# A change to a kernel

A Trainium2 kernel in raw Bass. Each change is traced through the code before it is run; then its result is given, and at the end why.

## The inputs

The reference program's inputs, by name, type and shape:

~~~text
x: float32 [16, 128, 256]
ctx_2048: float32 [16, 128, 256]
L0_attn_weight: float32 [2, 256]
L0_attn_bias: float32 [256]
L0_attn_decay_value: float32 [2, 1]
L0_xattn_decay: float32 [1, 16, 1]
L0_ffn_ln1_w: float32 [256]
L0_ffn_ln2_w: float32 [256]
L0_ffn_wq: float32 [256, 2048]
L0_ffn_wk: float32 [256, 2048]
L0_ffn_wv: float32 [256, 2048]
L0_ffn_wo: float32 [2048, 256]
L0_ffn_gate_w: float32 [16, 256]
L0_ffn_eg_w: float32 [16, 176, 256]
L0_ffn_eu_w: float32 [16, 176, 256]
L0_ffn_ed_w: float32 [16, 256, 176]
L0_ffn_sg_w: float32 [352, 256]
L0_ffn_su_w: float32 [352, 256]
L0_ffn_sd_w: float32 [256, 352]
~~~

## The kernel

This version passes the check below. Parts that the changes do not touch are left out, as marked.

~~~python
from contextlib import ExitStack
import concourse.bass as bass
from concourse import mybir
F32 = mybir.dt.float32
F32R = mybir.dt.float32r
ALU = mybir.AluOpType
ACT = mybir.ActivationFunctionType
P = 128
B, S, D = 16, 128, 256
NT = B * S // P
G = 4
TG = NT // G
N = TG * P
KD = D // P
H, HD = 16, 128
PAIRS = H // 2
STEPS = 2 * G
# ... lines 18 to 23 stand in the diff
WSPLIT = WT - P
SELP = 64
LN_EPS = 1e-5
# ... lines 27 to 30 left out
assert NT == B and H % 2 == 0 and CT == JB * BODIES and KD == 2
PRODUCTS = ((0, 0), (0, 1), (1, 0))
def decoder_layer(nc, x, xT, ctxT, bands, ident_in, mask_in, aw, bias, decay, columns, w_att, gateT, w_moe, out):
    with ExitStack() as ctx:
        def sb(name, shape, dt=F32, at=ctx):
            return at.enter_context(nc.sbuf_tensor(name, shape, dt))
        def sem(name):
            return ctx.enter_context(nc.semaphore(name))
        bank = [ctx.enter_context(nc.psum_tensor(f"bank{n}", [P, N], F32)) for n in range(8)]
        xs = sb("xs", [P, NT, D])
        x2 = sb("x2", [P, NT, D])
        xn = sb("xn", [P, NT, D])
        hT = [sb("hT_hi", [P, KD, NT * P], F32R), sb("hT_lo", [P, KD, NT * P], F32R)]
# ... lines 44 to 47 left out
        stats = sb("stats", [P, NT, 6])
        mv = sb("mv", [P, NT, 2])
        var = sb("var", [P, G, 2 * TG])
        std = sb("std", [P, G, 2 * TG])
# ... lines 52 to 57 stand in the diff
        w_qk = [sb("w_qk_hi", [P, 2, 2, KD, HD], F32R), sb("w_qk_lo", [P, 2, 2, KD, HD], F32R)]
        w_v = [sb("w_v_hi", [P, KD, 2 * HD], F32R), sb("w_v_lo", [P, KD, 2 * HD], F32R)]
        w_o = [sb("w_o_hi", [P, 2, D], F32R), sb("w_o_lo", [P, 2, D], F32R)]
        raw_m = sb("raw_m", [P, JB, WT])
        with ExitStack() as first:
            xT_sb = sb("xT_sb", [P, KD, NT * P], at=first)
            ctx_sb = sb("ctx_sb", [P, KD, NT * P], at=first)
            run_sb = sb("run_sb", [P, KD, NT * P], at=first)
            band = sb("band", [P, KD, D], at=first)
            pow0 = sb("pow0", [P, KD, D], at=first)
            pow1 = sb("pow1", [P, KD, D], at=first)
            wsum = sb("wsum", [P, KD, D], at=first)
            w1_row = sb("w1_row", [P, D], at=first)
            bias_row = sb("bias_row", [P, D], at=first)
            dv = sb("dv", [P, 2], at=first)
        with ExitStack() as second:
            v_sb = sb("v_sb", [P, NT, 2 * HD], at=second)
            qT = sb("qT", [P, N], at=second)
            kT = sb("kT", [P, N], at=second)
            pT = sb("pT", [P, N], at=second)
            oT = [sb("oT_hi", [P, G + 1, N], F32R, second), sb("oT_lo", [P, G + 1, N], F32R, second)]
            prob = sb("prob", [P, TG, S], at=second)
            rowmax = sb("rowmax", [P, TG], at=second)
# ... lines 81 to 107 stand in the diff
        ld_xT, ld_x, ld_ctx = (sems(*(f"{n}{g}" for g in range(G))) for n in ("ld_xT", "ld_x", "ld_ctx"))
        ld_qk = sems("ld_qk0", "ld_qk1")
        stored = sem("stored")
# ... lines 111 to 114 left out
        xn_ready, xn_T, h_hi, h_lo = sems("xn_ready", "xn_T", "h_hi", "h_lo")
        q_done, k_done, s_done, pt_done, o_done, v_done, wo_done = sems(
            "q_done", "k_done", "s_done", "pt_done", "o_done", "v_done", "wo_done")
        q_sbuf, k_sbuf, pt_sbuf, v_sbuf, o_hi, o_lo = sems("q_sbuf", "k_sbuf", "pt_sbuf", "v_sbuf", "o_hi", "o_lo")
        masked, nbias_ready, exp_done, rinv_ready, prob_ready, wo_added = sems(
# ... lines 120 to 122 left out
        squared, gate_split, zeroed, logit_done, centred, lexp_done, cw_ready, cw_T, cwT_ready, x_outer = sems(
            "squared", "gate_split", "zeroed", "logit_done", "centred", "lexp_done", "cw_ready", "cw_T", "cwT_ready", "x_outer")
        wm_hi_ready, wm_ready, g_done, u_done, c_done, d_done = sems(
            "wm_hi_ready", "wm_ready", "g_done", "u_done", "c_done", "d_done")
        silu_ready, gated_ready, hid_ready, hh_hi, hh_lo, acc_added, final_ready = sems(
            "silu_ready", "gated_ready", "hid_ready", "hh_hi", "hh_lo", "acc_added", "final_ready")
        def group_of(n):
            return slice(n * N, (n + 1) * N)
        def cols(n, w=P):
            return slice(n * w, (n + 1) * w)
# ... lines 133 to 141 left out
        LAST = PAIRS * STEPS
# ... lines 143 to 150 left out
        def _(sp):
            def load_group(dst, src, signal, g):
                sp.dma_start(dst[:, :, group_of(g)], src.rearrange("(c p) t -> p c t", p=P)[:, :, group_of(g)]).then_inc(signal[g], 16)
            load_group(ctx_sb, ctxT, ld_ctx, 0)
            load_group(xT_sb, xT, ld_xT, 0)
            sp.dma_start(band[:], bands).then_inc(ld_small, 16)
            sp.dma_start(w1_row[:], row_bcast(aw[1], D)).then_inc(ld_small, 16)
            sp.dma_start(dv[:], row_bcast(decay, 2)).then_inc(ld_small, 16)
            sp.dma_start(vec[:], columns).then_inc(ld_small, 16)
            sp.dma_start(bias_row[:], row_bcast(bias, D)).then_inc(ld_small, 16)
            sp.dma_start(ident[:], ident_in).then_inc(ld_small, 16)
            sp.dma_start(mask[:], mask_in).then_inc(ld_small, 16)
            for g in range(G):
                sp.dma_start(xs[:, tiles(g), :], x.rearrange("t p d -> p t d")[:, tiles(g), :]).then_inc(ld_x[g], 16)
# ... lines 165 to 167 left out
            def load_qk(pair, head):
                sp.dma_start(raw_qk[:, head], w_att[pair, :, cols(head, 2 * KD * HD)].rearrange(
                    "p (a c n) -> p a c n", a=2, c=KD)).then_inc(ld_qk[head], 16)
            def load_v(pair):
                sp.dma_start(raw_v[:], w_att[pair, :, cols(2, 2 * KD * HD)].rearrange(
                    "p (c n) -> p c n", c=KD)).then_inc(ld_v, 16)
            def load_o(pair):
                sp.dma_start(raw_o[:], w_att[pair, :, cols(3, 2 * D)].rearrange(
                    "p (a n) -> p a n", a=2)).then_inc(ld_o, 16)
            load_qk(0, 0)
            load_v(0)
# ... lines 179 to 185 stand in the diff
                load_v(i + 1)
                sp.wait_ge(qk_ready[1], i + 1)
# ... lines 188 to 196 stand in the diff
                sp.wait_ge(final_ready, TG * (g + 1))
                sp.dma_start(out.rearrange("t p d -> p t d")[:, tiles(g), :], xn[:, tiles(g), :]).then_inc(stored, 16)
            sp.wait_ge(stored, 16 * G)
        @block.tensor
        def _(pe):
            def split_matmul(out_ap, pairs, first=True, last=True, **kw):
                n, total = 0, len(pairs) * len(PRODUCTS)
                for stat, mov in pairs:
                    for a, b in PRODUCTS:
                        mm = nc.tensor.matmul(out_ap, stat(a), mov(b), start=first and n == 0,
                                              stop=last and n == total - 1, **kw)
                        n += 1
                return mm
            def attend_decay(g):
                pe.wait_ge(ld_xT[g], 16)
                for t in range(TG * g, TG * (g + 1)):
                    for c in range(KD):
                        mm = nc.tensor.matmul(bank[t // 2][:, cols(t % 2, D)], xT_sb[:, c, cols(t)], wsum[:, c, :],
                                              start=c == 0, stop=c == KD - 1)
                    if t % 2:
                        mm.then_inc(xw_done, 1)
            def turn_sums(g):
                pe.wait_ge(run_ready, g + 1)
                for t in range(TG * g, TG * (g + 1)):
                    if t % 2 == 0:
                        pe.wait_ge(x_added, t // 2 + 1)
                    for c in range(KD):
                        mm = nc.tensor.transpose(bank[t // 2][:, D * (t % 2) + P * c:D * (t % 2) + P * (c + 1)],
                                                 run_sb[:, c, cols(t)], ident[:])
                    if t % 2:
                        mm.then_inc(run_T, 1)
            def turn_normed(g, c, ps):
                for b in range(TG):
                    mm = nc.tensor.transpose(ps[:, cols(b)], xn[:, TG * g + b, cols(c)], ident[:])
                mm.then_inc(xn_T, 1)
# ... lines 232 to 243 left out
            def project(j, which, ps, chunks=range(KD)):
                head, g = j // G, j % G
                for c in chunks:
                    mm = split_matmul(ps[:], [(lambda a: w_qk[a][:, head, which, c, :],
                                               lambda b: hT[b][:, c, group_of(g)])], first=c == 0, last=c == KD - 1)
                return mm
            def weighted_values(n, j):
                head, g = j // G, j % G
                pe.wait_ge(pt_sbuf, n + 1)
                for b in range(TG):
                    mm = nc.tensor.matmul(O_PS[:, cols(b)], v_sb[:, TG * g + b, cols(head)], pT[:, cols(b)],
                                          start=True, stop=True)
                mm.then_inc(o_done, 1)
            def transpose_probs(n):
                pe.wait_ge(prob_ready, n + 1)
                for b in range(TG):
                    mm = nc.tensor.transpose(PT_PS[:, cols(b)], prob[:, b, :], ident[:])
                mm.then_inc(pt_done, 1)
            def values(i, g, first):
                for half in range(2):
                    if g:
                        pe.wait_ge(v_sbuf, 2 * G * i + 2 * (g - 1) + half + 1)
                    elif not first:
                        pe.wait_ge(wo_added, 2 * G * i - 2 + half + 1)
                    for b in range(2):
                        t = TG * g + 2 * half + b
                        mm = split_matmul(VO_PS[half][:, cols(b, D)],
                                          [(lambda a, c=c: hT[a][:, c, cols(t)], lambda m, c=c: w_v[m][:, c, :])
                                           for c in range(KD)])
                    mm.then_inc(v_done, 1)
            def project_out(pair, g):
                pe.wait_ge(o_lo, STEPS * pair + G + g + 1)
                for half in range(2):
                    if g:
                        pe.wait_ge(wo_added, 2 * G * pair + 2 * (g - 1) + half + 1)
                    else:
                        pe.wait_ge(v_sbuf, 2 * G * pair + 2 * (G - 1) + half + 1)
                    for b in range(2):
                        t = 2 * half + b
                        mm = split_matmul(VO_PS[half][:, cols(b, D)],
                                          [(lambda a, h=h: oT[a][:, G if h else g, cols(t)], lambda w, h=h: w_o[w][:, h, :])
                                           for h in range(2)])
                    mm.then_inc(wo_done, 1)
            def attention_step(i, j, first):
# ... lines 288 to 290 left out
                if first and j < G:
                    pe.wait_ge(h_lo, KD * (j + 1))
# ... lines 293 to 299 left out
                project(j, 0, Q_PS, [1]).then_inc(q_done, 1)
                if not first or j >= 1:
                    pe.wait_ge(k_sbuf, n)
                project(j, 1, K_PS).then_inc(k_done, 1)
# ... lines 304 to 309 left out
                if j >= 6:
                    if j == 6:
                        pe.wait_ge(o_ready, i + 1)
                    project_out(i, j - 6)
# ... lines 314 to 317 left out
                for b in range(TG):
                    mm = nc.tensor.matmul(S_PS[:, cols(b)], qT[:, cols(b)], kT[:, cols(b)], start=True, stop=True)
                mm.then_inc(s_done, 1)
            for g in range(G):
                turn_input(g)
# ... lines 323 to 364 stand in the diff
                    for b in range(2):
# ... lines 366 to 417 stand in the diff
            copy, square = ACT.Copy, ACT.Square
            def square_context(g):
                act.wait_ge(ld_ctx[g], 16)
                nc.scalar.activation(ctx_sb[:, :, group_of(g)], ctx_sb[:, :, group_of(g)], square).then_inc(ctx_sq, 1)
# ... lines 422 to 424 left out
            def affine(dst, g, at, ready, count, done):
                act.wait_ge(ready, count)
                for b in range(TG):
                    ins = nc.scalar.activation(dst[:, TG * g + b, :], xs[:, TG * g + b, :], ACT.Identity,
                                               bias=shift[:, g, at + b:at + b + 1], scale=rstd[:, g, at + b:at + b + 1])
                    ins.then_inc(done, 1)
            def high(norm, g, c, ps):
                act.wait_ge(xn_T, norm * G * KD + KD * g + c + 1)
                nc.scalar.activation(hT[0][:, c, group_of(g)], ps[:], copy, scale=lnw[:, norm, c:c + 1]).then_inc(h_hi, 1)
            def weights_high(loaded, value, raw, parts):
                act.wait_ge(loaded, value)
                nc.scalar.activation(parts[0], raw, copy).then_inc(w_hi_ready, 1)
# ... lines 437 to 453 left out
            def exponentials(n):
                act.wait_ge(nbias_ready, n + 1)
                for b in range(TG):
# ... lines 457 to 463 stand in the diff
                act.wait_ge(q_done, n + 1)
                nc.scalar.activation(qT[:], Q_PS[:], copy).then_inc(q_sbuf, 1)
                if j == 0:
                    if not first:
                        act.wait_ge(k_done, n)
                    weights_high(ld_qk[1], 16 * i + 16, *qk_parts(1))
                if j == 2:
# ... lines 471 to 480 stand in the diff
                        act.wait_ge(v_done, 2 * G * i + 2 * (j - 1) + half + 1)
# ... lines 482 to 491 stand in the diff
                    t = TG * g + b
                    ins = nc.scalar.activation(xn[:, t, :], xs[:, t, :], square, accum_out=mv[:, t, 0:1])
                ins.then_inc(squared, 1)
            def stream_root(g):
                square_root(2 * G + g + 1, g, TG)
            def exponentials_of_logits(g):
                act.wait_ge(centred, g + 1)
                nc.scalar.activation(logit[:, tiles(g), :], logit[:, tiles(g), :], ACT.Exp).then_inc(lexp_done, 1)
            def weight_rows(g):
                act.wait_ge(cw_T, g + 1)
# ... lines 502 to 526 stand in the diff
                if not first or s >= 2:
                    act.wait_ge(gated_ready, n - 1)
# ... lines 529 to 539 stand in the diff
                square_root(3 * G + g + 1, g, TG)
# ... lines 541 to 564 stand in the diff
        @block.gpsimd
        def _(pool):
            def weights_low(value, raw, parts, ready):
                pool.wait_ge(w_hi_ready, value)
                nc.gpsimd.tensor_tensor(parts[1], raw, parts[0].bitcast(F32), ALU.subtract).then_inc(ready, 1)
# ... lines 570 to 577 left out
            def second_layernorm(g):
                pool.wait_ge(ln2_ready, g + 1)
                for b in range(TG):
                    t = TG * g + b
                    nc.gpsimd.tensor_scalar(x2[:, t, :], xs[:, t, :], mv[:, t, 0:1], rstd[:, g, b:b + 1],
                                            ALU.subtract, ALU.mult).then_inc(x2_ready, 1)
# ... lines 584 to 590 left out
            weights_low(2, *v_parts(), v_ready)
            second_layernorm(0)
            def normalise(n):
# ... lines 594 to 600 stand in the diff
                if j == 0:
# ... lines 602 to 636 stand in the diff
        @block.vector
        def _(dve):
            chain = [0]
# ... lines 640 to 677 left out
            def shifts(g, at, done):
                nc.vector.scalar_tensor_tensor(shift[:, g, at:at + TG], mv[:, tiles(g), 0], -1.0,
                                               rstd[:, g, at:at + TG], ALU.mult, ALU.mult).then_inc(done, 1)
# ... lines 681 to 706 left out
            def low(norm, g, c, ps):
                dve.wait_ge(h_hi, norm * G * KD + KD * g + c + 1)
                nc.vector.scalar_tensor_tensor(hT[1][:, c, group_of(g)], ps[:], lnw[:, norm, c:c + 1],
                                               hT[0][:, c, group_of(g)].bitcast(F32), ALU.mult, ALU.subtract).then_inc(h_lo, 1)
# ... lines 711 to 736 left out
            def split_outputs(n, j):
# ... lines 738 to 741 left out
                nc.vector.tensor_tensor(oT[1][:, slot, :], O_PS[:], oT[0][:, slot, :].bitcast(F32),
                                        ALU.subtract).then_inc(o_lo, 1)
# ... lines 744 to 746 left out
            def add_outputs(pair, g, first=False):
                for half in range(2):
                    if first:
                        dve.wait_ge(x_copied, 2 * g + half + 1)
                    dve.wait_ge(wo_done, 2 * G * pair + 2 * g + half + 1)
                    nc.vector.tensor_tensor(xs[:, tiles(g, half), :], pair_of(VO_PS[half]), xs[:, tiles(g, half), :],
                                            ALU.add).then_inc(wo_added, 1)
            def attention_step(i, j, first):
                n = STEPS * i + j
                if not first or j >= 2:
                    copy_probs(n - 2)
                if not first or j >= 1:
                    row_bias(n - 1)
                if not first or j >= 2:
                    split_outputs(n - 2, (j - 2) % STEPS)
                if not first or j >= 1:
                    inverse_sum(n - 1)
                dve.wait_ge(k_done, n + 1)
                nc.vector.tensor_copy(kT[:], K_PS[:]).then_inc(k_sbuf, 1)
                if j < 2 and not first:
                    add_outputs(i - 1, j + 2)
                if j >= 6:
                    add_outputs(i, j - 6, first)
# ... lines 770 to 790 stand in the diff
                ts = tiles(g)
                dve.wait_ge(lexp_done, g + 1)
                link(nc.vector.tensor_reduce(lsum[:, ts], logit[:, ts, :], mybir.AxisListType.X, ALU.add))
                link(nc.vector.reciprocal(lsum[:, ts], lsum[:, ts]))
                link(nc.vector.tensor_tensor(logit[:, ts, :], logit[:, ts, :], per_tile(lsum[:, ts]), ALU.mult))
                for t in range(TG * g, TG * (g + 1)):
                    ins = nc.vector.max(best[:, t, :], logit[:, t, :])
                link(ins)
                link(nc.vector.memset(best[:, ts, TOPK:8], -1.0))
                for t in range(TG * g, TG * (g + 1)):
                    ins = nc.vector.match_replace(rest[:, t, :], best[:, t, :], logit[:, t, :], 0.0)
                link(ins)
                link(nc.vector.tensor_tensor(cw[:, ts, :], logit[:, ts, :], rest[:, ts, :], ALU.subtract))
                link(nc.vector.tensor_reduce(csum[:, ts], cw[:, ts, :], mybir.AxisListType.X, ALU.add))
                link(nc.vector.reciprocal(csum[:, ts], csum[:, ts]))
                link(nc.vector.tensor_tensor(cw[:, ts, :], cw[:, ts, :], per_tile(csum[:, ts]), ALU.mult))
                link(nc.vector.tensor_copy(cw_hi[:, ts, :], cw[:, ts, :]))
                dve.wait_ge(zeroed, 1)
                nc.vector.tensor_copy(cw_rows[:, ts, 0:E], cw_hi[:, ts, :].bitcast(F32))
# ... lines 810 to 834 stand in the diff
                dve.wait_ge(d_done, count)
                for half in range(2):
                    ins = nc.vector.tensor_tensor(xs[:, tiles(g, half), :], pair_of(ACC_PS[half]), xs[:, tiles(g, half), :], ALU.add)
                ins.then_inc(acc_added, 1)
            def expert_step(i, s, first):
                g, j, par = s // JB, s % JB, s % 2
                n = MSTEPS * i + s
                dve.wait_ge(silu_ready, n + 1)
                dve.wait_ge(u_done, n + 1)
                nc.vector.tensor_tensor(gated[:, par, :], U_PS[par][:], silu[:, par, :], ALU.mult).then_inc(gated_ready, 1)
                dve.wait_ge(gated_ready, n + 1)
                dve.wait_ge(c_done, n + 1)
                nc.vector.tensor_tensor(hid[:, par, :], CW_PS[:], gated[:, par, :], ALU.mult).then_inc(hid_ready, 1)
                if j == 0 and (not first or g >= 1):
                    add_group(n, (g - 1) % G, 2 * g if first else None)
                dve.wait_ge(hh_hi, n + 1)
                nc.vector.tensor_tensor(hh[1][:, par, :], hid[:, par, :], hh[0][:, par, :].bitcast(F32),
                                        ALU.subtract).then_inc(hh_lo, 1)
            def last_moments(g):
                dve.wait_ge(acc_added, G * (BODIES - 1) + g + 1)
                moments(g)
                nc.vector.tensor_scalar(var[:, g, 0:TG], mv[:, tiles(g), 1], LN_EPS, None, ALU.add).then_inc(var_ready, 1)
            def last_layernorm(g):
                invert(g, TG, 3 * G + g + 1)
                for b in range(TG):
                    t = TG * g + b
                    nc.vector.tensor_scalar(xn[:, t, :], xs[:, t, :], mv[:, t, 0:1], rstd[:, g, b:b + 1],
                                            ALU.subtract, ALU.mult).then_inc(final_ready, 1)
# ... lines 863 to 879 stand in the diff
                    expert_step(i, s, False)
            for s in range(MSTEPS):
                expert_step(BODIES - 1, s, False)
                if s >= JB and s % JB == 1:
                    last_moments(s // JB - 1)
                if s >= JB and s % JB == 3:
                    last_layernorm(s // JB - 1)
# ... lines 887 to 891 left out
def kernel(**inputs):
# ... lines 893 to 922 left out
    low = expert < E
# ... lines 924 to 946 left out
~~~

## The check

Each version is built for the chip and then run in the instruction-level simulator with its race detector on. The run must end, and the outputs must be finite and agree with the reference within bounds. A version can fail by a data race, a semaphore race, a deadlock, NaN or inf, wrong values, a read of memory that it has not written, or a refusal by the build. The simulator fills memory that was never written with NaN and refuses most reads of bytes that still belong to an earlier tile. The race detector takes semaphore waits and drains, with what follows from them, as order. Queue order serves between TensorE's matmuls and transposes, except in the row-tile case below; on another engine it does not order a compute instruction's write after an earlier compute instruction's read, whatever the distance. It also counts as data races, when nothing orders them, two engines on one PSUM bank and 32-partition quadrant, reads included; two matmuls from different row tiles of one tiling mode into one bank and quadrant; and two Pool instructions in which different Q7 cores both read or both write the same 16 partitions, the cores being counted from each operand's start partition. A wait on an engine's compute instruction covers its earlier compute instructions. Most reads of SBUF or PSUM bytes last written under another tensor's name are refused, padding included.

## Change 1, to the kernel above

~~~diff
--- before.py
+++ after.py
@@ -18,6 +18,7 @@
 E, TOPK, I, SI = 16, 6, 176, 352
 CT = -(-(E * I + SI) // P)
 JB = 5
+JB_EARLY = 3
 BODIES = CT // JB
 MSTEPS = G * JB
 WT = 2 * KD * P + D + P
@@ -52,6 +53,8 @@
         rstd = sb("rstd", [P, G, 2 * TG])
         shift = sb("shift", [P, G, 2 * TG])
         pause = sb("pause", [P, 1])
+        gate_raw = sb("gate_raw", [P, KD, E])
+        gate_w = [sb("gate_hi", [P, KD, E], F32R), sb("gate_lo", [P, KD, E], F32R)]
         raw_qk = sb("raw_qk", [P, 2, 2, KD, HD])
         raw_v = sb("raw_v", [P, KD, 2 * HD])
         raw_o = sb("raw_o", [P, 2, D])
@@ -81,27 +84,27 @@
             nbias = sb("nbias", [P, TG], at=second)
             rowsum = sb("rowsum", [P, TG], at=second)
             rinv = sb("rinv", [P, TG], at=second)
+            early = second.enter_context(ExitStack())
+            wm = [[sb(f"wm_{part}{j}", [P, w], F32R, early) for j in range(JB_EARLY)] for part, w in (("hi", WT), ("lo", WSPLIT))]
+            logit = sb("logit", [P, NT, E], at=early)
+            lmax = sb("lmax", [P, NT], at=early)
+            lsum = sb("lsum", [P, NT], at=early)
+            csum = sb("csum", [P, NT], at=early)
+            best = sb("best", [P, NT, 8], at=early)
+            rest = sb("rest", [P, NT, E], at=early)
+            cw = sb("cw", [P, NT, E], at=early)
+            cw_hi = sb("cw_hi", [P, NT, E], F32R, early)
+            cw_rows = sb("cw_rows", [P, NT, SELP], at=early)
+            cwT = sb("cwT", [SELP, NT * P], F32R, early)
         with ExitStack() as third:
-            wm = [sb("wm_hi", [P, JB, WT], F32R, third), sb("wm_lo", [P, JB, WSPLIT], F32R, third)]
-            gate_raw = sb("gate_raw", [P, KD, E], at=third)
-            gate_w = [sb("gate_hi", [P, KD, E], F32R, third), sb("gate_lo", [P, KD, E], F32R, third)]
-            logit = sb("logit", [P, NT, E], at=third)
-            lmax = sb("lmax", [P, NT], at=third)
-            lsum = sb("lsum", [P, NT], at=third)
-            csum = sb("csum", [P, NT], at=third)
-            best = sb("best", [P, NT, 8], at=third)
-            rest = sb("rest", [P, NT, E], at=third)
-            cw = sb("cw", [P, NT, E], at=third)
-            cw_hi = sb("cw_hi", [P, NT, E], F32R, third)
-            cw_rows = sb("cw_rows", [P, NT, SELP], at=third)
-            cwT = sb("cwT", [SELP, NT * P], F32R, third)
+            for part, w in enumerate((WT, WSPLIT)):
+                wm[part] += [sb(f"wm_{('hi', 'lo')[part]}{j}", [P, w], F32R, third) for j in range(JB_EARLY, JB)]
             silu = sb("silu", [P, 2, N], at=third)
             gated = sb("gated", [P, 2, N], at=third)
             hid = sb("hid", [P, 2, N], at=third)
             hh = [sb("hh_hi", [P, 2, N], F32R, third), sb("hh_lo", [P, 2, N], F32R, third)]
         Q_PS, K_PS, VO_PS, S_PS, PT_PS, O_PS = bank[0], bank[1], bank[2:4], bank[4], bank[5], bank[6]
-        Q_K_PS = (Q_PS, K_PS)
-        G_PS, U_PS, CW_PS, ACC_PS, R_PS = bank[0:2], bank[2:4], bank[4], bank[5:7], bank[7]
+        G_PS, ACC_PS, U_PS, CW_PS, R_PS = bank[0:2], bank[2:4], bank[4:6], bank[6], bank[7]
         def sems(*names):
             return [sem(n) for n in names]
         ld_small, ld_v, ld_o, ld_moe, ld_gate = sems("ld_small", "ld_v", "ld_o", "ld_moe", "ld_gate")
@@ -179,7 +182,8 @@
             load_qk(0, 1)
             load_o(0)
             sp.dma_start(raw_m[:], w_moe[0]).then_inc(ld_moe, 16)
-            with sp.Fori(0, PAIRS) as i:
+            sp.dma_start(gate_raw[:], gateT).then_inc(ld_gate, 16)
+            with sp.Fori(0, PAIRS - 1) as i:
                 sp.wait_ge(qk_ready[0], i + 1)
                 load_qk(i + 1, 0)
                 sp.wait_ge(v_ready, i + 1)
@@ -188,9 +192,7 @@
                 load_qk(i + 1, 1)
                 sp.wait_ge(o_ready, i + 1)
                 load_o(i + 1)
-            sp.wait_ge(wo_added, 2 * G * PAIRS)
-            sp.dma_start(gate_raw[:], gateT).then_inc(ld_gate, 16)
-            with sp.Fori(1, BODIES + 1) as i:
+            with sp.Fori(1, BODIES) as i:
                 sp.wait_ge(wm_ready, i * JB)
                 sp.dma_start(raw_m[:], w_moe[i]).then_inc(ld_moe, 16)
             for g in range(G):
@@ -323,42 +325,28 @@
             pe.wait_ge(h_lo, KD * G)
             for j in range(STEPS):
                 attention_step(0, j, True)
-            with pe.Fori(1, PAIRS) as i:
+            with pe.Fori(1, PAIRS - 1) as i:
                 for j in range(STEPS):
                     attention_step(i, j, False)
-            weighted_values(LAST - 2, STEPS - 2)
-            transpose_probs(LAST - 1)
-            project_out(PAIRS - 1, 2)
-            weighted_values(LAST - 1, STEPS - 1)
-            def turn_stream(g, banks, free):
+            def turn_stream(g, c, ps, free=None):
                 pe.wait_ge(xn_ready, NT + TG * (g + 1))
-                for c in range(KD):
-                    if free is not None:
-                        pe.wait_ge(*free(c))
-                    turn_normed(g, c, banks[c])
-            def logits(g, ps):
+                if free is not None:
+                    pe.wait_ge(*free)
+                turn_normed(g, c, ps)
+            def logits(g):
                 pe.wait_ge(h_lo, KD * (G + g + 1))
                 if g == 0:
                     pe.wait_ge(gate_split, 2)
                 for b in range(TG):
                     t = TG * g + b
-                    mm = split_matmul(ps[:, cols(b, E)], [(lambda a, c=c: hT[a][:, c, cols(t)],
+                    mm = split_matmul(R_PS[:, cols(b, E)], [(lambda a, c=c: hT[a][:, c, cols(t)],
                                                            lambda m, c=c: gate_w[m][:, c, :]) for c in range(KD)])
                 mm.then_inc(logit_done, 1)
             def turn_weights(g):
                 pe.wait_ge(cw_ready, g + 1)
-                if g:
-                    pe.wait_ge(cwT_ready, g)
                 for b in range(TG):
                     mm = nc.tensor.transpose(R_PS[0:SELP, cols(b)], cw_rows[:, TG * g + b, :], ident[:])
                 mm.then_inc(cw_T, 1)
-            turn_stream(0, Q_K_PS, None)
-            project_out(PAIRS - 1, 3)
-            logits(0, R_PS)
-            turn_stream(1, Q_K_PS, lambda c: (h_lo, KD * G + c + 1))
-            pe.wait_ge(wo_added, 2 * G * PAIRS)
-            logits(1, U_PS[1])
-            turn_weights(0)
             def down(n, j, par):
                 pe.wait_ge(hh_lo, n + 1)
                 for half in range(2):
@@ -366,52 +354,77 @@
                         t = 2 * half + b
                         mm = split_matmul(ACC_PS[half][:, cols(b, D)],
                                           [(lambda a: hh[a][:, par, cols(t)],
-                                            lambda m: wm[m][:, j, 2 * KD * P:2 * KD * P + D])],
+                                            lambda m: wm[m][j][:, 2 * KD * P:2 * KD * P + D])],
                                           first=j == 0 and b == 0, last=j == JB - 1, skip_group_check=True)
                 mm.then_inc(d_done, 1)
-            def expert_step(i, s, first):
+            def gate(i, s, first):
                 g, j, par = s // JB, s % JB, s % 2
-                n = MSTEPS * i + s
                 if g == 0:
                     pe.wait_ge(wm_ready, JB * i + j + 1)
                 if not first or s >= 2:
-                    pe.wait_ge(silu_ready, n - 1)
-                elif s == 1:
-                    pe.wait_ge(h_lo, KD * (G + 2))
-                split_matmul(G_PS[par][:], [(lambda a, c=c: wm[a][:, j, cols(c)],
+                    pe.wait_ge(silu_ready, MSTEPS * i + s - 1)
+                split_matmul(G_PS[par][:], [(lambda a, c=c: wm[a][j][:, cols(c)],
                                              lambda m, c=c: hT[m][:, c, group_of(g)]) for c in range(KD)]).then_inc(g_done, 1)
+            def up(i, s, first):
+                g, j, par = s // JB, s % JB, s % 2
                 if not first or s >= 2:
-                    pe.wait_ge(gated_ready, n - 1)
-                elif s == 1:
-                    pe.wait_ge(centred, 2)
-                split_matmul(U_PS[par][:], [(lambda a, c=c: wm[a][:, j, cols(KD + c)],
+                    pe.wait_ge(gated_ready, MSTEPS * i + s - 1)
+                split_matmul(U_PS[par][:], [(lambda a, c=c: wm[a][j][:, cols(KD + c)],
                                              lambda m, c=c: hT[m][:, c, group_of(g)]) for c in range(KD)]).then_inc(u_done, 1)
+            def weigh(i, s, first):
+                g, j, par = s // JB, s % JB, s % 2
+                n = MSTEPS * i + s
                 if first and j == 0:
                     pe.wait_ge(cwT_ready, g + 1)
                 if not first or s >= 1:
                     pe.wait_ge(hid_ready, n)
-                nc.tensor.matmul(CW_PS[:], wm[0][0:SELP, j, WSPLIT:WT], cwT[:, group_of(g)],
+                nc.tensor.matmul(CW_PS[:], wm[0][j][0:SELP, WSPLIT:WT], cwT[:, group_of(g)],
                                  start=True, stop=True).then_inc(c_done, 1)
                 if not first or s >= 1:
                     if j == 1 and (not first or g >= 1):
                         pe.wait_ge(acc_added, G * i + g)
                     down(n - 1, (j - 1) % JB, 1 - par)
+            for j in range(STEPS):
+                attention_step(PAIRS - 1, j, False)
+            turn_stream(0, 0, R_PS)
+            turn_stream(0, 1, Q_PS)
+            weighted_values(LAST - 2, STEPS - 2)
+            project_out(PAIRS - 1, 2)
+            transpose_probs(LAST - 1)
+            logits(0)
+            weighted_values(LAST - 1, STEPS - 1)
+            gate(0, 0, True)
+            project_out(PAIRS - 1, 3)
+            up(0, 0, True)
+            gate(0, 1, True)
+            turn_weights(0)
+            up(0, 1, True)
+            turn_stream(1, 0, R_PS, (cwT_ready, 1))
+            pe.wait_ge(wo_added, 2 * G * PAIRS)
             for s in range(MSTEPS):
-                expert_step(0, s, True)
                 g, j = s // JB, s % JB
-                if s == 0:
-                    turn_weights(1)
-                if g < 2 and j == 2:
-                    turn_stream(g + 2, (R_PS, R_PS), lambda c: (h_lo, KD * (G + g + 2) + 1) if c else (cwT_ready, g + 2))
-                if g < 2 and j == 3:
-                    logits(g + 2, R_PS)
-                if 1 <= g < 3 and j == 0:
-                    turn_weights(g + 1)
+                if s >= 2:
+                    gate(0, s, True)
+                    up(0, s, True)
+                if g + 1 < G:
+                    if j == 0 and g:
+                        turn_stream(g + 1, 0, R_PS, (cwT_ready, g + 1))
+                    if j == 1:
+                        turn_stream(g + 1, 1, R_PS, (h_lo, KD * (G + g + 1) + 1))
+                    if j == 2:
+                        logits(g + 1)
+                    if j == 4:
+                        turn_weights(g + 1)
+                weigh(0, s, True)
             with pe.Fori(1, BODIES - 1) as i:
                 for s in range(MSTEPS):
-                    expert_step(i, s, False)
+                    gate(i, s, False)
+                    up(i, s, False)
+                    weigh(i, s, False)
             for s in range(MSTEPS):
-                expert_step(BODIES - 1, s, False)
+                gate(BODIES - 1, s, False)
+                up(BODIES - 1, s, False)
+                weigh(BODIES - 1, s, False)
             down(MLAST - 1, JB - 1, 1)
         @block.scalar
         def _(act):
@@ -457,7 +470,7 @@
                     ins = nc.scalar.activation(prob[:, b, :], prob[:, b, :], ACT.Exp, bias=nbias[:, b:b + 1],
                                                scale=SCALE, accum_out=rowsum[:, b:b + 1])
                 ins.then_inc(exp_done, 1)
-            def attention_step(i, j, first):
+            def attention_step(i, j, first, last=False):
                 n = STEPS * i + j
                 if not first or j >= 1:
                     exponentials(n - 1)
@@ -471,10 +484,10 @@
                     if not first:
                         act.wait_ge(wo_done, 2 * G * i)
                     weights_high(ld_o, 16 * i + 16, *o_parts())
-                if j == 4:
+                if j == 4 and not last:
                     act.wait_ge(k_done, n)
                     weights_high(ld_qk[0], 16 * i + 32, *qk_parts(0))
-                if j == 5:
+                if j == 5 and not last:
                     weights_high(ld_v, 16 * i + 32, *v_parts())
                 if 1 <= j <= G:
                     for half in range(2):
@@ -482,10 +495,9 @@
                         nc.scalar.activation(v_sb[:, tiles(j - 1, half), :], pair_of(VO_PS[half]), copy).then_inc(v_sbuf, 1)
             for j in range(STEPS):
                 attention_step(0, j, True)
-            with act.Fori(1, PAIRS) as i:
+            with act.Fori(1, PAIRS - 1) as i:
                 for j in range(STEPS):
                     attention_step(i, j, False)
-            exponentials(LAST - 1)
             def sum_squares(g):
                 act.wait_ge(wo_added, 2 * G * (PAIRS - 1) + 2 * (g + 1))
                 for b in range(TG):
@@ -502,25 +514,25 @@
                 nc.scalar.activation(cwT[:, group_of(g)], R_PS[0:SELP, :], copy).then_inc(cwT_ready, 1)
             def expert_weights_high(body, j):
                 act.wait_ge(ld_moe, body * 16 + 16)
-                nc.scalar.activation(wm[0][:, j, :], raw_m[:, j, :], copy).then_inc(wm_hi_ready, 1)
+                nc.scalar.activation(wm[0][j][:], raw_m[:, j, :], copy).then_inc(wm_hi_ready, 1)
+            for j in range(STEPS):
+                attention_step(PAIRS - 1, j, False, last=True)
+                if j == 3:
+                    act.wait_ge(ld_gate, 16)
+                    nc.scalar.activation(gate_w[0][:], gate_raw[:], copy).then_inc(gate_split, 1)
+                if 4 <= j < 4 + JB_EARLY:
+                    expert_weights_high(0, j - 4)
             sum_squares(0)
+            stream_root(0)
+            exponentials(LAST - 1)
+            high(1, 0, 0, R_PS)
+            high(1, 0, 1, Q_PS)
             sum_squares(1)
-            stream_root(0)
+            exponentials_of_logits(0)
             stream_root(1)
-            for c in range(KD):
-                high(1, 0, c, Q_K_PS[c])
-            act.wait_ge(ld_gate, 16)
-            nc.scalar.activation(gate_w[0][:], gate_raw[:], copy).then_inc(gate_split, 1)
-            expert_weights_high(0, 0)
-            expert_weights_high(0, 1)
-            for c in range(KD):
-                high(1, 1, c, Q_K_PS[c])
-            exponentials_of_logits(0)
-            expert_weights_high(0, 2)
-            exponentials_of_logits(1)
-            expert_weights_high(0, 3)
             weight_rows(0)
-            def expert_step(i, s, first):
+            act.wait_ge(wo_done, 2 * G * PAIRS)
+            def expert_step(i, s, first, last=False):
                 g, j, par = s // JB, s % JB, s % 2
                 n = MSTEPS * i + s
                 act.wait_ge(g_done, n + 1)
@@ -529,11 +541,12 @@
                 nc.scalar.activation(silu[:, par, :], G_PS[par][:], ACT.Silu).then_inc(silu_ready, 1)
                 act.wait_ge(hid_ready, n + 1)
                 nc.scalar.activation(hh[0][:, par, :], hid[:, par, :], copy).then_inc(hh_hi, 1)
-                if s == 0:
-                    if not first:
-                        act.wait_ge(d_done, n)
+                if first and s < JB - JB_EARLY:
+                    expert_weights_high(i, JB_EARLY + s)
+                if s == 0 and not first:
+                    act.wait_ge(d_done, n)
                     expert_weights_high(i, JB - 1)
-                if s > MSTEPS - JB:
+                if s > MSTEPS - JB and not last:
                     act.wait_ge(d_done, n)
                     expert_weights_high(i + 1, j - 1)
             def root(g):
@@ -541,24 +554,22 @@
             for s in range(MSTEPS):
                 expert_step(0, s, True)
                 g, j = s // JB, s % JB
-                if s == 0:
-                    weight_rows(1)
-                if g < 2 and j == 0:
-                    sum_squares(g + 2)
-                if g < 2 and j == 1:
-                    stream_root(g + 2)
-                if g < 2 and j == 2:
-                    for c in range(KD):
-                        high(1, g + 2, c, R_PS)
-                if g < 2 and j == 3:
-                    exponentials_of_logits(g + 2)
-                if 1 <= g < 3 and j == 0:
-                    weight_rows(g + 1)
+                if g + 1 < G:
+                    if j < KD:
+                        high(1, g + 1, j, R_PS)
+                    if j == 1 and g + 2 < G:
+                        sum_squares(g + 2)
+                    if j == 2:
+                        exponentials_of_logits(g + 1)
+                        if g + 2 < G:
+                            stream_root(g + 2)
+                    if j == 4:
+                        weight_rows(g + 1)
             with act.Fori(1, BODIES - 1) as i:
                 for s in range(MSTEPS):
                     expert_step(i, s, False)
             for s in range(MSTEPS):
-                expert_step(BODIES - 1, s, False)
+                expert_step(BODIES - 1, s, False, last=True)
                 if s >= JB and s % JB == 2:
                     root(s // JB - 1)
             root(G - 1)
@@ -594,7 +605,7 @@
                 pool.wait_ge(rinv_ready, n + 1)
                 nc.gpsimd.tensor_tensor(prob[:], prob[:], rinv[:].rearrange("p (b o) -> p b o", o=1).to_broadcast([P, TG, S]),
                                         ALU.mult).then_inc(prob_ready, 1)
-            def attention_step(i, j, first):
+            def attention_step(i, j, first, last=False):
                 n = STEPS * i + j
                 if not first or j >= 1:
                     normalise(n - 1)
@@ -602,35 +613,36 @@
                     weights_low(4 * i + 3, *qk_parts(1), qk_ready[1])
                 if j == 2:
                     weights_low(4 * i + 4, *o_parts(), o_ready)
-                if j == 4:
+                if j == 4 and not last:
                     weights_low(4 * i + 5, *qk_parts(0), qk_ready[0])
-                if j == 5:
+                if j == 5 and not last:
                     weights_low(4 * i + 6, *v_parts(), v_ready)
             for j in range(STEPS):
                 attention_step(0, j, True)
                 if 1 <= j < G:
                     second_layernorm(j)
-            with pool.Fori(1, PAIRS) as i:
+            with pool.Fori(1, PAIRS - 1) as i:
                 for j in range(STEPS):
                     attention_step(i, j, False)
-            normalise(LAST - 1)
             def expert_weights_low(body, j):
                 pool.wait_ge(wm_hi_ready, body * JB + j + 1)
-                nc.gpsimd.tensor_tensor(wm[1][:, j, :], raw_m[:, j, 0:WSPLIT], wm[0][:, j, 0:WSPLIT].bitcast(F32),
+                nc.gpsimd.tensor_tensor(wm[1][j][:], raw_m[:, j, 0:WSPLIT], wm[0][j][:, 0:WSPLIT].bitcast(F32),
                                         ALU.subtract).then_inc(wm_ready, 1)
             def outer_residual(g):
                 pool.wait_ge(xn_ready, NT + TG * (g + 1))
                 for half in range(2):
                     nc.gpsimd.tensor_tensor(xs[:, tiles(g, half), :], xs[:, tiles(g, half), :], x2[:, tiles(g, half), :],
                                             ALU.add).then_inc(x_outer, 1)
-            pool.wait_ge(wo_added, 2 * G * PAIRS)
             nc.gpsimd.memset(cw_rows[:], 0.0).then_inc(zeroed, 1)
-            for j in range(JB):
+            for j in range(STEPS):
+                attention_step(PAIRS - 1, j, False, last=True)
+                if 4 <= j < 4 + JB_EARLY:
+                    expert_weights_low(0, j - 4)
+            normalise(LAST - 1)
+            for j in range(JB_EARLY, JB):
                 expert_weights_low(0, j)
-                if j < G:
-                    outer_residual(j) if j < 2 else None
-            outer_residual(2)
-            outer_residual(3)
+            for g in range(G):
+                outer_residual(g)
             with pool.Fori(1, BODIES) as i:
                 for j in range(JB):
                     expert_weights_low(i, j)
@@ -770,21 +782,22 @@
             for j in range(STEPS):
                 attention_step(0, j, True)
             dve.wait_ge(x_copied, 2 * G)
-            with dve.Fori(1, PAIRS) as i:
+            with dve.Fori(1, PAIRS - 1) as i:
                 for j in range(STEPS):
                     attention_step(i, j, False)
-            def stream_scale(g):
+            def stream_variance(g):
                 dve.wait_ge(squared, g + 1)
                 nc.vector.tensor_scalar(var[:, g, 0:TG], mv[:, tiles(g), 0], 1.0 / D, RMS_EPS, ALU.mult, ALU.add).then_inc(var_ready, 1)
+            def stream_scale(g):
                 invert(g, TG, 2 * G + g + 1)
                 for b in range(TG):
                     t = TG * g + b
                     nc.vector.tensor_scalar(xn[:, t, :], xs[:, t, :], rstd[:, g, b:b + 1], None, ALU.mult).then_inc(xn_ready, 1)
             def per_tile(ap):
                 return ap.rearrange("p (t o) -> p t o", o=1).to_broadcast([P, TG, E])
-            def centre(g, ps):
+            def centre(g):
                 dve.wait_ge(logit_done, g + 1)
-                found = ps[:, 0:TG * E].rearrange("p (t e) -> p t e", e=E)
+                found = R_PS[:, 0:TG * E].rearrange("p (t e) -> p t e", e=E)
                 link(nc.vector.tensor_reduce(lmax[:, tiles(g)], found, mybir.AxisListType.X, ALU.max))
                 nc.vector.tensor_tensor(logit[:, tiles(g), :], found, per_tile(lmax[:, tiles(g)]), ALU.subtract).then_inc(centred, 1)
             def route(g):
@@ -810,25 +823,27 @@
                 nc.vector.memset(cw_rows[:, ts, E:E + 1], 1.0)
                 nc.vector.tensor_tensor(cw_rows[:, ts, SELP // 2:SELP // 2 + E], cw[:, ts, :], cw_hi[:, ts, :].bitcast(F32),
                                         ALU.subtract).then_inc(cw_ready, 1)
+            for j in range(STEPS):
+                attention_step(PAIRS - 1, j, False)
+                if j == 4:
+                    dve.wait_ge(gate_split, 1)
+                    nc.vector.tensor_tensor(gate_w[1][:], gate_raw[:], gate_w[0][:].bitcast(F32), ALU.subtract).then_inc(gate_split, 1)
+            stream_variance(0)
+            stream_scale(0)
             copy_probs(LAST - 2)
             row_bias(LAST - 1)
             split_outputs(LAST - 2, STEPS - 2)
             inverse_sum(LAST - 1)
-            stream_scale(0)
+            low(1, 0, 0, R_PS)
+            low(1, 0, 1, Q_PS)
             add_outputs(PAIRS - 1, 2)
+            stream_variance(1)
             copy_probs(LAST - 1)
+            centre(0)
             split_outputs(LAST - 1, STEPS - 1)
+            route(0)
             stream_scale(1)
             add_outputs(PAIRS - 1, 3)
-            for c in range(KD):
-                low(1, 0, c, Q_K_PS[c])
-            dve.wait_ge(gate_split, 1)
-            nc.vector.tensor_tensor(gate_w[1][:], gate_raw[:], gate_w[0][:].bitcast(F32), ALU.subtract).then_inc(gate_split, 1)
-            for c in range(KD):
-                low(1, 1, c, Q_K_PS[c])
-            centre(0, R_PS)
-            centre(1, U_PS[1])
-            route(0)
             def add_group(count, g, ready=None):
                 if ready is not None:
                     dve.wait_ge(x_outer, ready)
@@ -863,17 +878,17 @@
             for s in range(MSTEPS):
                 expert_step(0, s, True)
                 g, j = s // JB, s % JB
-                if s == 0:
-                    route(1)
-                if g < 2 and j == 1:
-                    stream_scale(g + 2)
-                if g < 2 and j == 2:
-                    for c in range(KD):
-                        low(1, g + 2, c, R_PS)
-                if g < 2 and j == 3:
-                    centre(g + 2, R_PS)
-                if g < 2 and j == 4:
-                    route(g + 2)
+                if g + 1 < G:
+                    if j < KD:
+                        low(1, g + 1, j, R_PS)
+                    if j == 2:
+                        if g + 2 < G:
+                            stream_variance(g + 2)
+                        centre(g + 1)
+                    if j == 3:
+                        route(g + 1)
+                        if g + 2 < G:
+                            stream_scale(g + 2)
             dve.wait_ge(x_outer, 2 * G)
             with dve.Fori(1, BODIES - 1) as i:
                 for s in range(MSTEPS):
~~~

### Trace

1. Diff inventory.
- Constants: `JB_EARLY = 3`.
- SBUF: `gate_raw`/`gate_w` become permanent. `wm` is split per chunk, with chunks 0-2 and all routing buffers in `early` (above `second`) and chunks 3-4 in `third`.
- PSUM: G stays on banks 0-1. ACC moves to 2-3, U to 4-5, CW to 6; R stays on 7.
- SP: the gate load moves up, and the loops shorten to `PAIRS - 1` and `BODIES`.
- PE: pair 7 is unrolled, `gate/up/weigh` are split, and the tail is reordered through R_PS.
- ACT, Pool, DVE: pair 7 is unrolled, with early `wm` splits on ACT and Pool. `stream_variance` is split off, and the `last` flags drop the splits ahead for a next pair or body.

2. Space, in bytes per partition.
- Permanent: xs, x2, xn 49152; hT 32768; small statistics and gate 1412; raw and split attention weights 24576; raw_m 17920. The printed sum is 125828.
- `second`: 16384 + 6144 + 20480 + 2048 + 64 = 45120.
- `early`: 3·3584 + 3·3072 + 17088 = 37056.
- The total is 208004. The Trainium skill gives about 208 KiB usable, leaving about 4,800 for left-out lines 44-47. `ident` is 512, and `mask` is 512 if it is [P, S]. It probably fits; those lines are not printed, so a small doubt stays.

3. Does `third` overlap live `early` data? `third` needs 7168 + 6144 + 12288 + 8192 = 33792, below the about 45120 where `early` begins. It does not.
- `early`'s wm (about 45120 to 65088) overlies `first`'s run_sb, band and later tensors (to 59400). Those were consumed before pair 0's work; ACT's pair-7 waits follow DVE, PE and Pool chains from there.
- cw_rows starts at about 69888, beyond `first`, so Pool's memset before pair 7 hits nothing old.

4. What orders `third`'s writes after `second`'s reads?
- wm 3-4 lie on v_sb, silu on v_sb/qT, gated on qT/kT/pT, hid and hh on oT.
- ACT executes `act.wait_ge(wo_done, 2 * G * PAIRS)` (64) first. That is the last `project_out`, after every PE read of v_sb, qT, kT, pT and oT.
- Pool's low 3-4 wait `wm_hi_ready` 4 and 5. DVE's gated waits `silu_ready`, and hid and hh_lo come later on that chain. DVE's own reads of oT[0] precede o_lo, which PE awaited. Closed.

5. Weight counts with the last trips removed.
- SP loads pairs 1..7 for i = 0..6, so ld_qk, ld_v and ld_o reach 128. Pair 7 waits 16·7+16 = 128 for qk[1] and o; qk[0] and v were split in pair 6 at 16·6+32 = 128.
- Pool's `4 * i + 3` and `4 * i + 4` ask for 31 and 32; ACT gave 2 + 28 before pair 7, then two more.
- raw_m: bodies 1..4 load after wm_ready 5, 10, 15, 20. Body 0 splits chunks 0-2 in pair 7, 3 at s=0 and 4 at s=1. Later bodies take 0..3 at s=16..19 of the previous body and 4 at s=0; the last body takes none ahead. The chunk order stays 0..4.

6. Can pair 7's tail deadlock?
- ACT `sum_squares(0)` needs wo_added 58, given by `add_outputs(7,0)` at j=6. DVE `stream_variance(0)` takes squared, ACT `stream_root(0)` takes var, and DVE scales to xn_ready 20.
- PE turns group 0 into R_PS and Q_PS.
- DVE `copy_probs(62)` appears to need the transpose issued in PE step 63, judging by the old tail; that caller is left out. `weighted_values(62)` asks pt_sbuf 63, and `split_outputs(62)` gives o_lo 63 for `project_out(7,2)`.
- `row_bias(63)` releases ACT's `exponentials(63)`; `inverse_sum`, Pool `normalise(63)` and PE `transpose_probs(63)` follow.
- ACT `high` waits xn_T 9 and 10, and DVE `low` gives h_lo 10 for `logits(0)`.
- DVE then has wo_done 62, squared 2, pt_done 64, logit_done 1 and o_done 64, each issued by PE or ACT without needing a later DVE item. `weighted_values(63)` wants pt_sbuf 64, which comes before `centre(0)`. No cycle.

7. Shared oT slot G: `split_outputs(63)` overwrites what `project_out(7,2)` read. DVE's preceding `add_outputs(PAIRS - 1, 2)` waits wo_done 62. Closed.

8. PSUM handovers.
- Bank 0 (turn 0,1): ACT's last Q copy precedes the root that feeds xn_ready. `gate(0,0)` on bank 0 follows h_lo 10, so both Q_PS readers are done.
- Bank 1: `gate(0,1)` follows o_lo 64, past DVE's kT copy.
- Bank 4: `up(0,0)` follows o_lo 64, past `row_bias(63)`. Bank 5: `up(0,1)` likewise follows `copy_probs(63)`.
- Bank 6: the O_PS read is the instruction that raises o_lo.
- Banks 2-3: first `down` is at s=1, after `pe.wait_ge(wo_added, 2 * G * PAIRS)`. Closed.

9. R_PS inside body 0, first trips. `turn_weights(0)` waits cw_ready 1, after `centre(0)`; `turn_stream(1, 0)` waits cwT_ready 1.
- At s=1, turn (1,1) waits h_lo 11, raised by DVE after step 0, whose c_done 1 came from `weigh(0)`.
- At s=2, `logits(1)` waits h_lo 12. At s=4, `turn_weights(1)` waits cw_ready 2, after `centre(1)`. At s=5, turn (2,0) waits xn_ready 28 and cwT_ready 2.
- The dropped `cwT_ready, g` wait in `turn_weights` is therefore covered by the preceding turn. Trips s=5..14 repeat this for groups 2 and 3; s=15 needs cwT_ready 4 from s=14.

10. DVE against ACT in these trips. At s=2 DVE does `stream_variance(2)` (squared 3, ACT at s=1) then `centre(1)`. ACT takes centred 2, then `stream_root(2)`. At s=3 `route(1)` uses lexp_done 2 and `stream_scale(2)` that root. No inversion.

11. Residual: `outer_residual(0)` waits xn_ready 20 and follows low 3-4, done by ACT's s=1. At s=5 DVE's add waits x_outer 2 and d_done 5, from `weigh(5)`; PE's next `down(5)` at s=6 waits acc_added 1. Group 3's xn_ready 32 comes at s=8, so Pool drains. Closed.

12. Gate weights: ACT increments gate_split after ld_gate 16 at j=3; DVE waits 1, then adds 1; PE waits 2. cw_rows is zeroed by Pool, awaited through `zeroed`. Each new `wm` chunk is written whole by ACT, or in its WSPLIT width by Pool, before wm_ready.

13. Weighing: no race, cycle or unwritten read follows from the printed lines. The riskiest new access is writing `third` over attention buffers, closed by `act.wait_ge(wo_done, 2 * G * PAIRS)`; the shared R_PS is closed by its alternating h_lo, cw_ready and cwT_ready waits. The remaining doubt is the space margin in step 2. The forecast is a pass.

Verdict before the run: it passes the check (chance of passing: 84 in 100).

### Result

The version passed the check.

## Why change 1 passed

A near version failed with a data race:

~~~text
PsumBankConflict: PSUM bank conflict (core 0): PE WRITE(bank2) and the earlier DVE READ(bank2) both use PSUM bank 2, partitions 0-31, and nothing orders them: the earlier instruction is DVE instruction #1180 and engine PE is only synchronized with DVE instructions through #1179.
Prior Instruction I-5495 : DVE TensorTensor wait:S[wo_done]>=59 out=[dt.float32@xs_set+1024:[[4096, 128], [1, 512]]] in=[dt.float32@bank2_set:[[512, 128], [1, 512]], dt.float32@xs_set+1024:[[4096, 128], [1, 512]]] op=AluOpType.add  update:S[wo_added]++1
[cut]
~~~

From that version to this one:

~~~diff
--- before.py
+++ after.py
@@ -326,5 +326,5 @@
             for j in range(STEPS):
                 attention_step(0, j, True)
-            with pe.Fori(1, PAIRS) as i:
+            with pe.Fori(1, PAIRS - 1) as i:
                 for j in range(STEPS):
                     attention_step(i, j, False)
@@ -409,5 +409,5 @@
                 if g + 1 < G:
                     if j == 0 and g:
-                        turn_stream(g + 1, 0, R_PS)
+                        turn_stream(g + 1, 0, R_PS, (cwT_ready, g + 1))
                     if j == 1:
                         turn_stream(g + 1, 1, R_PS, (h_lo, KD * (G + g + 1) + 1))
~~~

The easiest break is in the handover of pair 7. On each engine that now writes the pair out, the loop must stop before it, and PE has `with pe.Fori(1, PAIRS - 1) as i:`, so pairs 1 to 6 run in the loop and pair 7 once after it.

The near version kept `pe.Fori(1, PAIRS)` beside the unrolled `attention_step(PAIRS - 1, j, False)`, so PE ran pair 7 twice. The message's `wo_done` >= 59 is 2·4·7 + 2·1 + 0 + 1, and xs offset 1024 is tile 4: DVE's `add_outputs(7, 1)`, first half, reading bank 2.

In the passing version the next write there is `project_out(7, 2)`, which waits `wo_added` 56 + 2 + 0 + 1 = 59, exactly that read. In the repeat, pair 7's waits are stale: `values(7, 0)` waits only for `wo_added` 55. The PE write is not named; it is likely one of the repeat's first writes to VO_PS, and the dispatch lines are left out.

The deciding rule, from the check and the message, is that two engines on one PSUM bank and quadrant need an order; the Trainium skill's PSUM page states the same hazard for the chip.

The trace in hindsight. The forecast was right. Steps 5 to 9 carried it, with counts that recompute. One slip: step 4's "hid and hh on oT". hid spans 21504 to 25600 and pT ends at 22528, so its first 1024 bytes lie on pT; the `wo_done` 64 wait covers that too.

Step 1 noted "pair 7 is unrolled", but no step set PE's loop bound beside the unrolled copy, where the near version broke. Steps 2 and 6 leaned on left-out lines: the space margin of about 4,800 bytes, and the caller of the transpose that feeds `copy_probs(62)`. The pass settles both for the build and simulator.

To carry over. When the last trip of a loop is written out after it, check on each engine that writes it out that the loop's bound drops by one: a repeated trip's absolute semaphore waits are already met and guard nothing.
